# Low part of the layer-0 output split (`x1_lo`) moved from the Pool engine to the Vector engine

A Trainium2 kernel in raw Bass, reviewed for correctness before it was run.

## The reference

~~~python
import numpy as np
import jax
import jax.numpy as jnp
def _softmax(x, axis=-1):
    return jax.nn.softmax(x, axis=axis)
def _gelu(x):
    return jax.nn.gelu(x, approximate=True)
def _silu(x):
    return jax.nn.silu(x)
def _sigmoid(x):
    return jax.nn.sigmoid(x)
def _layernorm(x, axis=-1, eps=1e-05):
    m = jnp.mean(x, axis=axis, keepdims=True)
    v = jnp.var(x, axis=axis, keepdims=True)
    return (x - m) / jnp.sqrt(v + eps)
def _scatter_add(tgt, idx, src, axis=0):
    return tgt.at[idx].add(src)
def _segment_sum(src, seg, n):
    return jax.ops.segment_sum(src, seg, n)
kernel_name = 'mk_adj_resnorm_d2_adj_r2_602e7c'
def setup_inputs(seed: int=0):
    np.random.seed(seed)
    _w = jnp.asarray
    def _rec_inputs():
        import jax
        import jax.numpy as jnp
        _gk = jax.random.key(seed)
        x = -0.0002928 + 1 * jax.random.normal(jax.random.fold_in(_gk, 1), (8, 1024, 128), jnp.float32)
        _w = (1.0 + jnp.arange(1024, dtype=jnp.float32)) ** (-0.5)
        _w = _w / _w.mean()
        _pij = jnp.clip(0.0078125 * _w[:, None] * _w[None, :], 0.0, 1.0)
        _a = jax.random.uniform(jax.random.fold_in(_gk, 2), (8, 1024, 1024)) < _pij
        _a = jnp.logical_or(_a, jnp.swapaxes(_a, -1, -2))
        _a = jnp.logical_or(_a, jnp.eye(1024, dtype=bool))
        _af = _a.astype(jnp.float32)
        _af = _af * jax.random.uniform(jax.random.fold_in(_gk, 3), (8, 1024, 1024), jnp.float32, 0.05, 5.22011)
        adj = _af
        return (x, adj)
    x, adj = _rec_inputs()
    def _L0_gnn_setup():
        import jax, jax.numpy as jnp
        import numpy as np
        NEG_SLOPE = -0.2
        MASK_VAL = -9000000000000000.0
        key = jax.random.key(seed)
        k1, k2, k3, k4 = jax.random.split(key, 4)
        B, N, F, O = (8, 1024, 128, 128)
        x = jax.random.normal(k1, (B, N, F), dtype=jnp.float32)
        adj = jax.random.normal(k2, (B, N, N), dtype=jnp.float32)
        bw = 1.414 * np.sqrt(6.0 / (F + O))
        W_a = jax.random.uniform(k3, (F, O), minval=-bw, maxval=bw, dtype=jnp.float32)
        bb = 1.414 * np.sqrt(6.0 / (1 + O))
        bias = jax.random.uniform(k4, (1, O), minval=-bb, maxval=bb, dtype=jnp.float32)
        return {'x': x, 'adj': adj, 'W_a': W_a, 'bias': bias}
    _L0_gnn_all = _L0_gnn_setup()
    _L0_gnn_in = {k: v for k, v in _L0_gnn_all.items() if k in ('W_a', 'bias')}
    del _L0_gnn_all
    def _L1_gnn_setup():
        import jax, jax.numpy as jnp
        import numpy as np
        key = jax.random.key(seed)
        k1, k2, k3, k4 = jax.random.split(key, 4)
        B, N, F_in, F_out = (8, 1024, 128, 128)
        x = jax.random.normal(k1, (B, N, F_in), dtype=jnp.float32)
        adj = jax.random.uniform(k2, (B, N, N), dtype=jnp.float32)
        stdv = 1.0 / np.sqrt(F_out)
        weight = jax.random.uniform(k3, (F_in, F_out), dtype=jnp.float32, minval=-stdv, maxval=stdv)
        bias = jax.random.uniform(k4, (F_out,), dtype=jnp.float32, minval=-stdv, maxval=stdv)
        return {'x': x, 'adj': adj, 'weight': weight, 'bias': bias}
    _L1_gnn_all = _L1_gnn_setup()
    _L1_gnn_in = {k: v for k, v in _L1_gnn_all.items() if k in ('weight', 'bias')}
    del _L1_gnn_all
    return {'x': x, 'adj': adj, 'L0_gnn_W_a': _L0_gnn_in['W_a'], 'L0_gnn_bias': _L0_gnn_in['bias'], 'L1_gnn_weight': _L1_gnn_in['weight'], 'L1_gnn_bias': _L1_gnn_in['bias']}
def reference(x, adj, L0_gnn_W_a, L0_gnn_bias, L1_gnn_weight, L1_gnn_bias):
    import jax
    import jax.numpy as jnp
    def _L0_gnn_ref(x, adj, W_a, bias):
        import jax, jax.numpy as jnp
        import numpy as np
        NEG_SLOPE = -0.2
        MASK_VAL = -9000000000000000.0
        Xp = jnp.einsum('bnf,fo->bno', x, W_a)
        A = jnp.einsum('bno,bmo->bnm', Xp, Xp)
        mag = jnp.linalg.norm(A, axis=2, keepdims=True)
        A = A / (mag * jnp.swapaxes(mag, 1, 2))
        e = jnp.where(A >= 0, A, NEG_SLOPE * A)
        att = jnp.where(adj > 0, e, MASK_VAL)
        att = jax.nn.softmax(att, axis=2)
        h = jnp.einsum('bnm,bmf->bnf', att, x) + bias
        return jax.nn.elu(h)
    def _L1_gnn_ref(x, adj, weight, bias):
        import jax, jax.numpy as jnp
        import numpy as np
        support = jnp.einsum('bni,io->bno', x, weight)
        out = jnp.einsum('bnm,bmo->bno', adj, support)
        return out + bias
    x = _layernorm(x + _L0_gnn_ref(x, adj, L0_gnn_W_a, L0_gnn_bias), axis=-1)
    x = _layernorm(x + _L1_gnn_ref(x, adj, L1_gnn_weight, L1_gnn_bias), axis=-1)
    return x
_drawn_inputs = setup_inputs
def setup_inputs(seed=0):
    import zlib
    import numpy as np
    out = dict(_drawn_inputs(seed))
    spreads = {}
    factors = {'L0_gnn_W_a': 200.0, 'L1_gnn_bias': 7.665}
    for name, (base, spread) in spreads.items():
        noise = np.random.default_rng([zlib.crc32(name.encode()), seed]).standard_normal(out[name].shape)
        drawn = base * np.exp(spread * noise) if base else spread * noise
        out[name] = jnp.asarray(drawn.astype(out[name].dtype))
    for name, factor in factors.items():
        out[name] = (out[name] * factor).astype(out[name].dtype)
    return out
~~~

## The kernel before

This version passed the check below.

Parts that the change does not touch are left out, as marked.

~~~python
from contextlib import ExitStack
import concourse.bass as bass
from concourse import mybir
F32 = mybir.dt.float32
F32R = mybir.dt.float32r
BF16 = mybir.dt.bfloat16
ALU = mybir.AluOpType
ACT = mybir.ActivationFunctionType
P = 128
SLOPE = -0.2
MASKED = -2.0 ** 126
TOP = 3.0e38
EPS = 1e-5
OLD, NEXT, OWN = "old", "next", "own"
class Step:
    def __init__(self, j, parity, old=True, next=True, own=True):
        self.j, self.parity, self.old, self.next, self.own = j, parity, old, next, own
class Ring:
    BANKS = 4
    def __init__(self, plan):
        self.plan = plan
        self.first = [item for part, item in plan if part == NEXT]
# ... lines 23 to 40 left out
def gnn_kernel(nc, x, adj, w_a, bias0, weight, bias1, out):
    B, N, F = x.shape
    T = N // P
    HT = T // 2
    HN = N // 2
    QT = T // 4
    QN = N // 4
    CH = 2
    NCH = T // CH
# ... lines 50 to 63 left out
    with ExitStack() as ctx:
        def sb(name, shape, dt=F32):
            return ctx.enter_context(nc.sbuf_tensor(name, shape, dt))
        def psum(name, shape, dt=F32):
            return ctx.enter_context(nc.psum_tensor(name, shape, dt))
        def sem(name):
            return ctx.enter_context(nc.semaphore(name))
# ... lines 71 to 88 left out
        y = sb("y", [P, T, F])
        x1_hi = sb("x1_hi", [P, T, F], F32R)
        x1_lo = sb("x1_lo", [P, T, F], F32R)
        z = sb("z", [P, T, F])
        stats = sb("stats", [P, T, 6])
# ... lines 94 to 138 left out
        stat1_ready, rstd1_ready = sem("stat1_ready"), sem("rstd1_ready")
        x1_ready, x1hi_ready, x1lo_ready = sem("x1_ready"), sem("x1hi_ready"), sem("x1lo_ready")
        z_ready = sem("z_ready")
        stat2_ready, rstd2_ready = sem("stat2_ready"), sem("rstd2_ready")
# ... lines 143 to 148 left out
        def steps(eng, one_step):
# ... lines 150 to 154 left out
            one_step(Step(B, B % 2, next=False, own=False))
        met = {"sp": sem("met_sp"), "pool": sem("met_pool"), "dve": sem("met_dve")}
        def hold(eng, name):
            eng.sem_inc(met[name], 1)
# ... lines 159 to 223 left out
        def _(pe):
            def opened(step, item):
                turn = ring.turn(step, item)
                if step is not None and step.old or turn > 0:
                    pe.wait_ge(bank_free[ring.bank(step, item)], turn)
                return banks[:, ring.bank(step, item)]
            def transposes(dst, tiles):
                for t, tile in enumerate(tiles):
                    mm = pe.transpose(dst[:, t * P:(t + 1) * P], tile, ident[:])
                mm.then_inc(ring_full, 1)
# ... lines 234 to 271 left out
            def scores(st, i, j):
                if i == 0:
                    pe.wait_ge(xs_split, j + 1)
                rows = slice(i * P, (i + 1) * P)
                for hf in range(2):
                    cols = slice(hf * HN, (hf + 1) * HN)
                    if st.old or i > 0:
                        pe.wait_ge((negv_half, negv_ready)[hf], j * T + i)
# ... lines 280 to 305 left out
            def aggregate(st, j, q):
                if q == 0:
                    pe.wait_ge(x1lo_ready, j * 2 + 2)
                wait_taken(pe, st, ("adjT", q * QT + QT - 1, 0), ("adjT", q * QT + QT - 1, 1))
                if q >= 1:
                    pe.wait_ge(ut_ready, j * 4 + q)
                split_product(u_ps, (x1_hi, x1_lo), (adj_hi[:, q % 2], adj_lo[:, q % 2])).then_inc(u_full, 1)
            def project(st, j, half):
                dst = opened(st, ("w", half))
# ... lines 315 to 329 left out
            def one_step(st):
                j, old, own, next = st.j, st.old, st.own, st.next
                for i in range(T):
                    if own:
                        scores(st, i, j)
                    if i == 1 and old:
                        transpose_h(st, j - 1, 3)
                    if i == 6 and own:
                        transpose_h(st, j, 1)
                    if own and i > 0:
                        transpose_p(st, i - 1, j)
                    if i == 0:
# ... lines 342 to 346 left out
                        if next:
                            for g in range(2):
                                prep_xT(st, j + 1, 1 - st.parity, g)
                    if i == 1 and next:
                        for g in range(2):
                            prep_xp(st, g)
                    if i == 2 and next:
                        prep_gram(st)
                        for g in range(2):
                            prep_xpT(st, g)
                    if i == 3:
# ... lines 358 to 360 left out
                        if own:
                            attend(st, 0, j, old)
                    if i == 4 and own:
                        transpose_h(st, j, 0)
                    if i == 6 and old:
                        project(st, j - 1, 0)
                    if 4 <= i < T - 1:
# ... lines 368 to 376 left out
                                prep_xsT(st, j + 1)
                        if own:
                            for t in range(2 * i - 6, 2 * i - 4):
                                transpose_adj(st, t)
                    if i == 7:
                        if old:
                            aggregate(st, j - 1, 3)
                            project(st, j - 1, 1)
                        if own:
                            attend(st, 2, j, True)
            steps(pe, one_step)
        @block.scalar
        def _(act):
            def take(step, item, dst):
                src = wait_full(act, step, item)
                nc.scalar.copy(dst, tiles_of(src, HT)).then_inc(freed(step, item), 1)
            def take_hi(step, item, dst):
                src = wait_full(act, step, item)
                nc.scalar.copy(dst, src if item[0] == "xsT" else tiles_of(src, HT)).then_inc(hi_ready, 1)
            def take_p(st, i, j, any_before):
                q = i // QT
                if i % QT == 0 and (any_before or q >= 2):
                    act.wait_ge(h_full, j * 4 + (q - 1))
                for g in range(2):
                    take_hi(st, ("pT", i, g), p_place(p_hi, i, g))
            def take_adj(st, i):
                if not st.old:
                    return
                if i % QT == 0 and i >= HT:
                    act.wait_ge(u_full, (st.j - 1) * 4 + (i // QT - 1))
                for g in range(2):
                    take_hi(st, ("adjT", i, g), p_place(adj_hi, i, g))
            def take_h(j, q):
                act.wait_ge(h_full, j * 4 + (q + 1))
                nc.scalar.copy(h_t[:, q % 2], h_ps).then_inc(ht_ready, 1)
            def take_u(j, q):
                act.wait_ge(u_full, j * 4 + (q + 1))
                nc.scalar.copy(u_t[:, (q % 2) * QN:(q % 2 + 1) * QN], u_ps).then_inc(ut_ready, 1)
            def take_gram(j):
                act.wait_ge(gram_full, j + 1)
                nc.scalar.copy(gram[:], gram_ps).then_inc(gram_ready, 1)
            def prep_xT(step, g):
                take(step, ("xT", g), xp_t[:, g * HT:(g + 1) * HT, :])
            def prep_xp(step, g):
                take(step, ("xp", g), xp[:, g * HT:(g + 1) * HT, :])
            def prep_xpT(step, g):
                take(step, ("xpT", g), xp_t[:, g * HT:(g + 1) * HT, :])
            def prep_xsT(step, parity):
                for g in range(2):
                    take_hi(step, ("xsT", g), xs_hi[:, parity, g * HN:(g + 1) * HN])
            def high_x(j, g, parity, any_before):
                if any_before:
                    if g == 0:
                        act.wait_ge(h_full, j * 4)
                    act.wait_ge(x_used, (j - 1) * 2 + (g + 1))
                tiles = slice(g * HT, (g + 1) * HT)
                nc.scalar.copy(x_hi[:, tiles], x_nat[:, parity, tiles]).then_inc(xhi_ready, 1)
            def store_norm(j):
                act.wait_ge(shift_ready, j + 1)
                for r in range(HT):
                    last = nc.scalar.activation(z[:, r, :], z[:, r, :], ACT.Identity, scale=rstd2[:, r:r + 1],
                                                bias=shift[:, r:r + 1])
                last.then_inc(out_ready[0], 1)
            def high_x1(j, g):
                act.wait_ge(x1_ready, j * 2 + (g + 1))
                tiles = slice(g * HT, (g + 1) * HT)
                nc.scalar.copy(x1_hi[:, tiles], y[:, tiles]).then_inc(x1hi_ready, 1)
            def exp_of_h(st, g):
                wait_taken(act, st, ("h", 2 * g), ("h", 2 * g + 1))
                nc.scalar.activation(exp_h[:], y[:, g * HT:(g + 1) * HT], ACT.Exp).then_inc(exph_ready, 1)
            prep_xT(None, 0)
            prep_xT(None, 1)
            prep_xp(None, 0)
            prep_xp(None, 1)
            prep_xpT(None, 0)
            prep_xpT(None, 1)
            take_gram(0)
            prep_xsT(None, 0)
            def one_step(st):
                j, old, own, next = st.j, st.old, st.own, st.next
                def exponentials(i):
                    if own:
                        act.wait_ge(negv_ready, j * T + i + 1)
                        nc.scalar.activation(score[:, i % 2], score[:, i % 2], ACT.Exp, scale=-1.0,
                                             bias=neg_max[:, st.parity, i:i + 1],
                                             accum_out=total[:, st.parity, i:i + 1]).then_inc(p_ready, 1)
                for i in range(T):
                    if own:
                        for hf in range(2):
                            act.wait_ge(score_full, j * (2 * T) + (2 * i + hf + 1))
                            nc.scalar.activation(score[:, i % 2, hf * HN:(hf + 1) * HN], s_ps[:, hf], ACT.Relu,
                                                 scale=SLOPE - 1.0).then_inc(relu_ready, 1)
                    if i == 0:
                        if old:
                            take_p(st, T - 1, j - 1, True)
                            take_adj(st, 0)
                        exponentials(i)
                        if old:
                            take_h(j - 1, 3)
                        if next:
                            for g in range(2):
                                prep_xT(st, g)
                    if i == 1:
                        if own:
                            take_p(st, 0, j, old)
                        if old:
                            exp_of_h(st, 1)
                        if own:
                            high_x(j, 0, st.parity, old)
                        if next:
                            for g in range(2):
                                prep_xp(st, g)
                        exponentials(i)
                    if i == 2:
                        if own:
                            high_x(j, 1, st.parity, old)
                            take_p(st, 1, j, old)
                        if next:
                            take_gram(j + 1)
                            for g in range(2):
                                prep_xpT(st, g)
                        exponentials(i)
                    if i == 3:
                        if own:
                            take_p(st, 2, j, old)
                        if old:
                            high_x1(j - 1, 0)
                        take_adj(st, 1)
                        exponentials(i)
                        if own:
                            take_h(j, 0)
                        if old:
                            high_x1(j - 1, 1)
                    if i >= 4:
                        if own:
                            take_p(st, i - 1, j, old)
                        if i < T - 1:
                            exponentials(i)
                        if old and own:
                            take_u(j - 1, i - 4)
                        if i == T - 1:
                            exponentials(i)
                    if i == 5:
                        if own:
                            take_h(j, 1)
                        if next:
                            prep_xsT(st, 1 - st.parity)
                    if 4 <= i < T - 1:
                        take_adj(st, 2 * i - 6)
                        if i == 6 and own:
                            exp_of_h(st, 0)
                        take_adj(st, 2 * i - 5)
                    if i >= 4 and old and not own:
                        take_u(j - 1, i - 4)
                    if i == 7:
                        if old:
                            store_norm(j - 1)
                        if own:
                            take_h(j, 2)
            steps(act, one_step)
        @block.gpsimd
        def _(pool):
            nc.gpsimd.memset(neg_half[:], -0.5).then_inc(setup, 1)
            nc.gpsimd.memset(ident[:], 0.0).then_inc(setup, 1)
            pool.wait_ge(setup, 2)
            nc.gpsimd.affine_select(out=ident[:], in_=ident[:], compare_op=ALU.not_equal, fill=1.0, base=0,
                                    pattern=[[-1, P]], channel_multiplier=1).then_inc(setup, 1)
            pool.wait_ge(const_in, 64)
            def scale_xp(step, j):
                wait_taken(pool, step, ("y", 1))
                nc.gpsimd.tensor_tensor(rmag[:], magsq[:], neg_half[:], ALU.pow).then_inc(rmag_ready, 1)
                pool.wait_ge(rmag_ready, j + 1)
                nc.gpsimd.tensor_tensor(xp[:], xp[:], rmag[:].unsqueeze(2).broadcast_to([P, T, F]), ALU.mult
                                        ).then_inc(xs_ready, 1)
            def inverse_std(stat_count, sems, counts, layer, tiles):
                stat_ready, eps_ready, done = sems
                mean_var, inv = ((mv, rstd), (mv2, rstd2))[layer]
                pool.wait_ge(stat_ready, stat_count)
                hold(pool, "pool")
                nc.gpsimd.tensor_scalar(var_eps[:, layer, tiles], mean_var[:, tiles, 1], EPS, 1.0, ALU.add, ALU.mult
                                        ).then_inc(eps_ready, 1)
                pool.wait_ge(eps_ready, counts)
                nc.gpsimd.tensor_tensor(inv[:, tiles], var_eps[:, layer, tiles], neg_half[:, tiles], ALU.pow
                                        ).then_inc(done, 1)
            def inverse_std0(j):
                inverse_std(j * 2 + 2, (stat1_ready, eps1_ready, rstd1_ready), j + 1, 0, slice(0, T))
            def inverse_std1(j, g):
                inverse_std(j * 2 + (g + 1), (stat2_ready, eps2_ready, rstd2_ready), j * 2 + (g + 1), 1,
                            slice(g * HT, (g + 1) * HT))
            def shift_of_norm(j):
                nc.gpsimd.tensor_scalar(neg_mean[:], mv2[:, 0:HT, 0], -1.0, 0.0, ALU.mult, ALU.add
                                        ).then_inc(mean_negated, 1)
                pool.wait_ge(mean_negated, j + 1)
                pool.wait_ge(rstd2_ready, j * 2 + 1)
                nc.gpsimd.tensor_tensor(shift[:], neg_mean[:], rstd2[:, 0:HT], ALU.mult).then_inc(shift_ready, 1)
            def low_x(j, g, parity):
                pool.wait_ge(xhi_ready, j * 2 + (g + 1))
                tiles = slice(g * HT, (g + 1) * HT)
                nc.gpsimd.tensor_tensor(x_lo[:, tiles], x_nat[:, parity, tiles], x_hi[:, tiles].bitcast(F32),
                                        ALU.subtract).then_inc(xlo_ready, 1)
            def low_x1(j, g):
                pool.wait_ge(x1hi_ready, j * 2 + (g + 1))
                tiles = slice(g * HT, (g + 1) * HT)
                nc.gpsimd.tensor_tensor(x1_lo[:, tiles], y[:, tiles], x1_hi[:, tiles].bitcast(F32), ALU.subtract
                                        ).then_inc(x1lo_ready, 1)
            def start_z(j, g):
                pool.wait_ge(out_done[g], (j + 1) * 16)
                hold(pool, "pool")
                tiles = slice(g * HT, (g + 1) * HT)
                nc.gpsimd.tensor_tensor(z[:, tiles], y[:, tiles], b1_sb[:].unsqueeze(1).broadcast_to([P, HT, F]),
                                        ALU.add).then_inc(z_ready, 1)
            scale_xp(None, 0)
            def one_step(st):
                j = st.j
                for i in range(T):
                    if st.own:
                        pool.wait_ge(mask_ready, j * T + i + 1)
                        for hf in range(2):
                            pool.wait_ge(relu_ready, j * (2 * T) + (2 * i + hf + 1))
                            cols = slice(hf * HN, (hf + 1) * HN)
                            nc.gpsimd.tensor_tensor(score[:, i % 2, cols], score[:, i % 2, cols],
                                                    maskadd[:, i % 2, cols], ALU.add).then_inc(lrelu_ready, 1)
                    if i == 1 and st.own:
                        low_x(j, 0, st.parity)
                    if i == 2:
                        if st.own:
                            low_x(j, 1, st.parity)
                        if st.old:
                            inverse_std0(j - 1)
                    if i == 3 and st.old:
                        low_x1(j - 1, 0)
                        low_x1(j - 1, 1)
                    if i == 4:
                        if st.old:
                            start_z(j - 1, 0)
                        if st.next:
                            scale_xp(st, j + 1)
                    if i == 5 and st.old:
                        start_z(j - 1, 1)
                    if i == 7 and st.old:
                        inverse_std1(j - 1, 0)
                        shift_of_norm(j - 1)
                        inverse_std1(j - 1, 1)
            steps(pool, one_step)
        @block.vector
        def _(dve):
            def row_mask(j, parity, i):
                if i % CH == 0:
                    dve.wait_ge(adj_in[i // CH], (j + 1) * 16)
                nc.vector.tensor_scalar(maskadd[:, i % 2], adj_nat[:, parity, i // CH, i % CH], 0.0, MASKED,
                                        ALU.is_le, ALU.mult).then_inc(mask_ready, 1)
            def negate_and_max(st, i):
                low = (neg_part[:, i % 2:i % 2 + 1], neg_max[:, st.parity, i:i + 1])
                for hf in range(2):
                    cols = slice(hf * HN, (hf + 1) * HN)
                    dve.wait_ge(lrelu_ready, st.j * (2 * T) + (2 * i + hf + 1))
                    if hf == 1:
                        dve.wait_ge(negv_half, st.j * T + (i + 1))
                    hold(dve, "dve")
                    nc.vector.tensor_tensor_reduce(score[:, i % 2, cols], s_ps[:, hf], score[:, i % 2, cols],
                                                   -1.0, (TOP, low[0])[hf], ALU.add, ALU.min, low[hf]
                                                   ).then_inc((negv_half, negv_ready)[hf], 1)
            def take_lo(step, item, hi, lo):
                dve.wait_ge(hi_ready, split.number(step, item) + 1)
                src = banks[:, ring.bank(step, item)]
                if item[0] != "xsT":
                    src = tiles_of(src, HT)
                nc.vector.tensor_tensor(lo, src, hi.bitcast(F32), ALU.subtract).then_inc(freed(step, item), 1)
            def take_p(st, i):
                for g in range(2):
                    take_lo(st, ("pT", i, g), p_place(p_hi, i, g), p_place(p_lo, i, g))
            def take_adj(st, i):
                if st.old:
                    for g in range(2):
                        take_lo(st, ("adjT", i, g), p_place(adj_hi, i, g), p_place(adj_lo, i, g))
            def norm_squares(step):
                for g in range(2):
                    if g == 1:
                        wait_taken(dve, step, ("y", 0))
                        hold(dve, "dve")
                    src = wait_full(dve, step, ("y", g))
                    for t in range(HT):
                        r = g * HT + t
                        last = nc.vector.tensor_tensor_reduce(exp_h[:, t, :], src[:, t * F:(t + 1) * F], xp[:, r, :],
                                                              1.0, 0.0, ALU.mult, ALU.add, magsq[:, r:r + 1])
                    last.then_inc(freed(step, ("y", g)), 1)
            def split_xsT(step, parity):
                for g in range(2):
                    cols = slice(g * HN, (g + 1) * HN)
                    take_lo(step, ("xsT", g), xs_hi[:, parity, cols], xs_lo[:, parity, cols])
                wait_taken(dve, step, ("xsT", 1))
                dve.sem_inc(xs_split, 1)
            def statistics(src, mean_var, g, j, raw, done):
                tiles = range(g * HT, (g + 1) * HT)
                for r in tiles:
                    last = nc.vector.bn_stats(stats[:, r, :], src[:, r, :])
                last.then_inc(raw, 1)
                dve.wait_ge(raw, j * 2 + (g + 1))
                hold(dve, "dve")
                for r in tiles:
                    last = nc.vector.bn_aggr(mean_var[:, r, :], stats[:, r, :])
                last.then_inc(done, 1)
            def finish_attention(st, j, q, parity):
                dve.wait_ge(p_ready, j * T + (q + 1) * QT)
                tiles = slice(q * QT, (q + 1) * QT)
                nc.vector.reciprocal(rtotal[:, tiles], total[:, parity, tiles]).then_inc(rtotal_ready, 1)
                src = wait_full(dve, st, ("h", q))
                if q == 0 and st.old:
                    dve.wait_ge(z_ready, (j - 1) * 2 + 1)
                dve.wait_ge(rtotal_ready, j * 4 + (q + 1))
                for t in range(QT):
                    r = q * QT + t
                    last = nc.vector.scalar_tensor_tensor(y[:, r, :], src[:, t * F:(t + 1) * F], rtotal[:, r:r + 1],
                                                          b0_sb[:], ALU.mult, ALU.add)
                last.then_inc(freed(st, ("h", q)), 1)
            def add_residual0(j, g):
                tiles = slice(g * HT, (g + 1) * HT)
                dve.wait_ge(exph_ready, j * 2 + (g + 1))
                nc.vector.scalar_tensor_tensor(y[:, tiles], y[:, tiles], 0.0, x_hi[:, tiles].bitcast(F32), ALU.max,
                                               ALU.add).then_inc(high_added, 1)
                dve.wait_ge(high_added, j * 2 + (g + 1))
                nc.vector.tensor_tensor(y[:, tiles], y[:, tiles], x_lo[:, tiles].bitcast(F32), ALU.add
                                        ).then_inc(x_used, 1)
                dve.wait_ge(x_used, j * 2 + (g + 1))
                nc.vector.scalar_tensor_tensor(y[:, tiles], exp_h[:], 1.0, y[:, tiles], ALU.min, ALU.add
                                               ).then_inc(y_ready, 1)
            def statistics0(j, g):
                dve.wait_ge(y_ready, j * 2 + (g + 1))
                statistics(y, mv, g, j, half_stats1, stat1_ready)
            def layer_norm0(j, g):
                dve.wait_ge(rstd1_ready, j + 1)
                for r in range(g * HT, (g + 1) * HT):
                    last = nc.vector.tensor_scalar(y[:, r, :], y[:, r, :], mv[:, r, 0:1], rstd[:, r:r + 1],
                                                   ALU.subtract, ALU.mult)
                last.then_inc(x1_ready, 1)
            def finish_layer1(st, j, half):
                src = wait_full(dve, st, ("w", half))
                dve.wait_ge(z_ready, j * 2 + (half + 1))
                zh = z[:, half * HT:(half + 1) * HT, :]
                nc.vector.tensor_tensor(zh, tiles_of(src, HT), zh, ALU.add).then_inc(freed(st, ("w", half)), 1)
            def statistics1(st, j, half):
                wait_taken(dve, st, ("w", half))
                statistics(z, mv2, half, j, half_stats2, stat2_ready)
            def store_norm(j):
                dve.wait_ge(rstd2_ready, j * 2 + 2)
                for r in range(HT, T):
                    last = nc.vector.tensor_scalar(z[:, r, :], z[:, r, :], mv2[:, r, 0:1], rstd2[:, r:r + 1],
                                                   ALU.subtract, ALU.mult)
                last.then_inc(out_ready[1], 1)
            for half in range(2):
                nc.vector.memset(z[:, half * HT, 0:1], 0.0).then_inc(out_done[half], 16)
            dve.wait_ge(const_in, 64)
            norm_squares(None)
            row_mask(0, 0, 0)
            split_xsT(None, 0)
            def one_step(st):
                j, old, own, next = st.j, st.old, st.own, st.next
                for i in range(T):
                    if i == 0:
                        if old:
                            take_p(st, T - 1)
                        if own:
                            negate_and_max(st, i)
                            row_mask(j, st.parity, i + 1)
                        if old:
                            finish_attention(st, j - 1, 2, 1 - st.parity)
                            take_adj(st, 0)
                            add_residual0(j - 1, 0)
                    if i == 1:
                        if old:
                            finish_attention(st, j - 1, 3, 1 - st.parity)
                        if own:
                            take_p(st, 0)
                            negate_and_max(st, i)
                            row_mask(j, st.parity, i + 1)
                        if old:
                            add_residual0(j - 1, 1)
                    if i == 2:
                        if own:
                            take_p(st, 1)
                            negate_and_max(st, i)
                        if old:
                            statistics0(j - 1, 0)
                            statistics0(j - 1, 1)
                        if own:
                            row_mask(j, st.parity, i + 1)
                    if i == 3:
                        if own:
                            take_p(st, 2)
                        if next:
                            norm_squares(st)
                        if old:
                            layer_norm0(j - 1, 0)
                        if own:
                            negate_and_max(st, i)
                        if old:
                            layer_norm0(j - 1, 1)
                        if own:
                            row_mask(j, st.parity, i + 1)
                        take_adj(st, 1)
                    if i == 4:
                        if own:
                            row_mask(j, st.parity, i + 1)
                            take_p(st, 3)
                            finish_attention(st, j, 0, st.parity)
                            negate_and_max(st, i)
                        take_adj(st, 2)
                        take_adj(st, 3)
                    if i == 5:
                        if own:
                            row_mask(j, st.parity, i + 1)
                            take_p(st, 4)
                            negate_and_max(st, i)
                        if next:
                            split_xsT(st, 1 - st.parity)
                        take_adj(st, 4)
                        take_adj(st, 5)
                    if i == 6:
                        if own:
                            row_mask(j, st.parity, i + 1)
                            finish_attention(st, j, 1, st.parity)
                            take_p(st, 5)
                            negate_and_max(st, i)
                        if old:
                            finish_layer1(st, j - 1, 0)
                        take_adj(st, 6)
                        take_adj(st, 7)
                        if old:
                            statistics1(st, j - 1, 0)
                    if i == 7:
                        if own:
                            take_p(st, 6)
                            negate_and_max(st, i)
                        if old:
                            finish_layer1(st, j - 1, 1)
                            statistics1(st, j - 1, 1)
                        if next:
                            row_mask(j + 1, 1 - st.parity, 0)
                        if old:
                            store_norm(j - 1)
            steps(dve, one_step)
_INS = ["x", "adj", "L0_gnn_W_a", "L0_gnn_bias", "L1_gnn_weight", "L1_gnn_bias"]
_OUTS = [((8, 1024, 128), "float32")]
def kernel(**inputs):
    import numpy as _np
    import concourse.bacc as _bacc
    from concourse import mybir as _mybir
    from concourse.bass_utils import run_bass_kernel_spmd as _run
    nc = _bacc.Bacc("TRN2", target_bir_lowering=False, num_devices=1)
    arrays, args = {}, []
    for name in _INS:
        a = _np.ascontiguousarray(inputs[name])
        arrays[f"in_{name}_dram"] = a
        args.append(nc.dram_tensor(f"in_{name}_dram", a.shape, _mybir.dt.from_np(a.dtype), kind="ExternalInput").ap())
    for i, (shape, dtype) in enumerate(_OUTS):
        dt = _mybir.dt.from_np(_np.dtype(dtype))
        args.append(nc.dram_tensor(f"out_{i}_dram", shape, dt, kind="ExternalOutput").ap())
    gnn_kernel(nc, *args)
    r = _run(nc, [arrays], core_ids=[0])
    return r.results[0]["out_0_dram"]
~~~

## The change

The layer-0 result in `y` is split into `x1_hi` and `x1_lo` for the second layer's aggregation. This version takes the subtraction that makes `x1_lo` off the Pool engine, where a two-input elementwise operation is slow, and runs it on the Vector engine at the end of trip 3. It keeps the same wait on `x1hi_ready` and the same increments of `x1lo_ready`, so TensorE's `aggregate` is unchanged. Pool gets shorter trips and can reach `start_z` and `scale_xp` sooner.

~~~diff
--- before.py
+++ after.py
@@ -573,13 +573,8 @@
                 pool.wait_ge(xhi_ready, j * 2 + (g + 1))
                 tiles = slice(g * HT, (g + 1) * HT)
                 nc.gpsimd.tensor_tensor(x_lo[:, tiles], x_nat[:, parity, tiles], x_hi[:, tiles].bitcast(F32),
                                         ALU.subtract).then_inc(xlo_ready, 1)
-            def low_x1(j, g):
-                pool.wait_ge(x1hi_ready, j * 2 + (g + 1))
-                tiles = slice(g * HT, (g + 1) * HT)
-                nc.gpsimd.tensor_tensor(x1_lo[:, tiles], y[:, tiles], x1_hi[:, tiles].bitcast(F32), ALU.subtract
-                                        ).then_inc(x1lo_ready, 1)
             def start_z(j, g):
                 pool.wait_ge(out_done[g], (j + 1) * 16)
                 hold(pool, "pool")
                 tiles = slice(g * HT, (g + 1) * HT)
@@ -602,11 +597,8 @@
                         if st.own:
                             low_x(j, 1, st.parity)
                         if st.old:
                             inverse_std0(j - 1)
-                    if i == 3 and st.old:
-                        low_x1(j - 1, 0)
-                        low_x1(j - 1, 1)
                     if i == 4:
                         if st.old:
                             start_z(j - 1, 0)
                         if st.next:
@@ -708,8 +700,13 @@
                 for r in range(g * HT, (g + 1) * HT):
                     last = nc.vector.tensor_scalar(y[:, r, :], y[:, r, :], mv[:, r, 0:1], rstd[:, r:r + 1],
                                                    ALU.subtract, ALU.mult)
                 last.then_inc(x1_ready, 1)
+            def low_x1(j, g):
+                dve.wait_ge(x1hi_ready, j * 2 + (g + 1))
+                tiles = slice(g * HT, (g + 1) * HT)
+                nc.vector.tensor_tensor(x1_lo[:, tiles], y[:, tiles], x1_hi[:, tiles].bitcast(F32), ALU.subtract
+                                        ).then_inc(x1lo_ready, 1)
             def finish_layer1(st, j, half):
                 src = wait_full(dve, st, ("w", half))
                 dve.wait_ge(z_ready, j * 2 + (half + 1))
                 zh = z[:, half * HT:(half + 1) * HT, :]
@@ -773,8 +770,11 @@
                             layer_norm0(j - 1, 1)
                         if own:
                             row_mask(j, st.parity, i + 1)
                         take_adj(st, 1)
+                        if old:
+                            low_x1(j - 1, 0)
+                            low_x1(j - 1, 1)
                     if i == 4:
                         if own:
                             row_mask(j, st.parity, i + 1)
                             take_p(st, 3)
~~~

## The check

The check is the build for the chip, then a run in the instruction-level simulator with its race detector on. The run must end, and the outputs must be finite and agree with the reference within bounds. The ways it can end:

A. it passes
B. a data race: two accesses to the same memory (SBUF, PSUM or DRAM) that nothing orders, a PSUM bank conflict among them
C. a semaphore race: a wait that different increments can meet, or an increment or clear that is not ordered with a wait and can change what the wait sees
D. deadlock or hang: instructions wait on each other for ever, whether the build finds the cycle, the simulator stops, or the run times out
E. NaN or inf turns up in an output or on the way
F. wrong values: finite, but they differ from the reference by more than the check allows
G. a read of memory that was never written or still holds another tile's data, or an access out of bounds
H. the build refuses the kernel: no space, an operand or instruction that the hardware rules do not allow, or a check of the builder such as low-precision accumulation
I. the chip stops the program with an error

## The review, before the run

**`x1lo_ready` counts.** Two increments per graph before and after. `aggregate` waits `j * 2 + 2`. Safe.

**`x1_lo` reuse.** DVE overwrites it while TensorE's last `aggregate` of the previous graph could still read it. `low_x1` waits for `x1hi_ready`. ACT increments that in `high_x1`, after its own earlier `take_u(j, 3)` waited on `u_full`. The order carries over. Safe.

**`low_x1` reading `y` and `x1_hi`.** `layer_norm0` increments `x1_ready`, ACT waits on it and increments `x1hi_ready`, and DVE waits on that. This closes the same-engine read-after-write too. The next writer of `y` is `finish_attention(st, j, 0, ...)`, behind its wait on `rtotal_ready`, which its own `reciprocal` raises, issued after `low_x1` on the same DVE queue. Safe.

**Deadlock.** DVE now stops at the end of trip 3 until ACT runs `high_x1(j - 1, 1)`. ACT comes there after `exponentials(3)` and `take_h(j, 0)`. Those need `negate_and_max` of row 3 and the earlier `take_p` calls, all issued on DVE before `low_x1`. TensorE's `attend(st, 0, ...)` needs nothing that DVE issues later. No cycle found.

**Shapes and dtypes.** The operands are unchanged and all lie in SBUF from partition 0, so DVE can take them.

**What the removed Pool code also ordered.** Pool still reads `y` in `start_z`: `nc.gpsimd.tensor_tensor(z[:, tiles], y[:, tiles], b1_sb...`. Its own wait is `pool.wait_ge(out_done[g], (j + 1) * 16)`, which concerns only the earlier output store from `z`. Nothing in `start_z` waits on `x1_ready`. Before the change, Pool ran `low_x1(j - 1, 0)` and `low_x1(j - 1, 1)` in trip 3. Their `x1hi_ready` waits placed Pool after both `layer_norm0` halves. Those waits are gone from Pool.

*Steps with `own` true.* At i == 4 Pool waits `mask_ready >= j * T + 5`, which is the mask of row 4. DVE issues that `row_mask(j, st.parity, i + 1)` at i == 3, after `layer_norm0(j - 1, 1)`. DVE completes in order, as every `last.then_inc` in this kernel assumes, so `start_z` is still ordered in steps 1 to 7, though only by accident.

*The final step, `Step(B, B % 2, next=False, own=False)`.* The whole `if st.own` block is skipped, so Pool waits on neither `mask_ready` nor `relu_ready`. `scale_xp` is skipped too. With B = 8, Pool's sequence is `inverse_std0(7)`, then `start_z(7, 0)`, `start_z(7, 1)`.

`inverse_std0(7)` waits on `stat1_ready >= 16` and `eps1_ready >= 8`, and its last instruction increments `rstd1_ready` to 8. `start_z(7, 0)` then waits `out_done[0] >= 128`. That is 16 from the setup memset plus seven stores, graphs 0 to 6. The store of graph 6 is released by step 7, and it says nothing about graph 7's normalisation.

On DVE, `layer_norm0(7, 0)` starts on `rstd1_ready >= 8`, the increment Pool has just made. It rewrites `y[:, 0:4]` in place, and `layer_norm0(7, 1)` rewrites `y[:, 4:8]`. Pool reads the same tiles in `start_z` with no semaphore path from these writes. `hold(pool, "pool")` touches only Pool's own `met` counter in the code shown. Both engines are released at the same moment, so the accesses are unordered and also likely to overlap in time.

DVE's later `z_ready` wait in `finish_layer1` orders Pool before DVE's use of `z`. It does nothing for `y`. If the detector let this pass, graph 7's residual would hold partly unnormalised values.

**Least trusted place:** `start_z` in the drain step, reading `y` against `layer_norm0`. A `pool.wait_ge(x1_ready, j * 2 + (g + 1))` in `start_z` would restore the order.

**Other Pool work.** `inverse_std1` waits on `stat2_ready`, and `shift_of_norm` follows it on Pool behind its own waits. Neither relied on `x1hi_ready`.

Chances: A 5%, B 87%, C 1%, D 2%, E 0.5%, F 3%, G 0.5%, H 0.7%, I 0.3%.

Forecast: B

## The result

The version failed with a data race.

~~~text
RaceCondition: Single-core race (core 0)
WRITE(y) without proper synchronization with prior op READ(y) which is Pool instruction #241, but this WRITE is only synchronized with Pool instructions through #240.
Prior Instruction I-4063 :  PL TensorTensor out=[dt.float32@z_set:[[1024, 128], [1, 512]]] in=[dt.float32@y_set:[[1024, 128], [1, 512]], dt.float32@b1_sb_set:[[128, 128], [0, 4], [1, 128]]] op=AluOpType.add  update:S[z_ready]++1
Current Instruction I-5392 : DVE TensorScalarPtr wait:S[rstd1_ready]>=8 out=[dt.float32@y_set:[[1024, 128], [1, 128]]] in=[dt.float32@y_set:[[1024, 128], [1, 128]], dt.float32@mv_set:[[16, 128], [1, 1]], dt.float32@rstd_set:[[8, 128], [1, 1]]] op0=AluOpType.subtract reverse0=False op1=AluOpType.mult reverse1=False apply_transpose=False is_tensor_scalar_addr=False is_scalar_tensor_tensor=False is_tensor_tensor_scan=False negate_second_output=False 
~~~

## The repair

A later version passed the same check. Against the failing version:

~~~diff
--- before.py
+++ after.py
@@ -571,18 +571,19 @@
                 nc.gpsimd.tensor_tensor(shift[:], neg_mean[:], rstd2[:, 0:HT], ALU.mult).then_inc(shift_ready, 1)
             def low_x(j, g, parity):
                 pool.wait_ge(xhi_ready, j * 2 + (g + 1))
                 tiles = slice(g * HT, (g + 1) * HT)
                 nc.gpsimd.tensor_tensor(x_lo[:, tiles], x_nat[:, parity, tiles], x_hi[:, tiles].bitcast(F32),
                                         ALU.subtract).then_inc(xlo_ready, 1)
             def start_z(j, g):
                 pool.wait_ge(out_done[g], (j + 1) * 16)
                 hold(pool, "pool")
+                pool.wait_ge(x1_ready, j * 2 + (g + 1))
                 tiles = slice(g * HT, (g + 1) * HT)
                 nc.gpsimd.tensor_tensor(z[:, tiles], y[:, tiles], b1_sb[:].unsqueeze(1).broadcast_to([P, HT, F]),
                                         ALU.add).then_inc(z_ready, 1)
             scale_xp(None, 0)
             def one_step(st):
                 j = st.j
                 for i in range(T):
                     if st.own:
                         pool.wait_ge(mask_ready, j * T + i + 1)
~~~

## Why

**The fault.** `start_z` reads `y` on Pool: `nc.gpsimd.tensor_tensor(z[:, tiles], y[:, tiles], b1_sb...`. It must see the `y` that DVE's `layer_norm0` has rewritten in place. Apart from `hold`, whose shown part touches only Pool's own `met` counter, its only wait is `pool.wait_ge(out_done[g], (j + 1) * 16)`, which concerns the previous store out of `z` and says nothing of `y`.

Before the change, Pool ran `low_x1(j - 1, 0)` and `low_x1(j - 1, 1)` at `i == 3`, ahead of `start_z`. Each began with `pool.wait_ge(x1hi_ready, j * 2 + (g + 1))`. ACT raises `x1hi_ready` only after waiting on `x1_ready`, which `layer_norm0` raises. Those waits therefore also put `start_z` behind both normalised halves. The change moved them to DVE, and Pool lost that path.

**Why the last step fails.** In steps 1 to 7 `own` is true, and Pool waits `mask_ready >= j * T + 5` at `i == 4`. One increment comes from the `row_mask` before the steps. Trips 0 to 3 of step 0 add four more, giving 5, and each further step adds 8. The increment that reaches `j * T + 5` is the fourth that step j issues, in trip 3 after `layer_norm0(j - 1, 1)`, so with DVE completing in order `start_z` is still ordered.

In `Step(B, B % 2, next=False, own=False)` that block is skipped. Pool runs `inverse_std0(7)`, then `start_z(7, 0)`, with nothing between them that depends on DVE's normalisation.

DVE's `layer_norm0` waits `rstd1_ready >= j + 1`. The message shows `wait:S[rstd1_ready]>=8`, so j is 7, which occurs only in that last step. No race with a smaller value is reported, which fits the `mask_ready` order in the earlier steps.

The prior operation is a Pool add of `y` and `b1_sb` over 512 elements per partition. That is HT * F = 4 * 128, with `update:S[z_ready]++1`, so it is a `start_z`. The write is known to follow Pool only through #240, while the read is #241. This fits #240 being the `pow` that increments `rstd1_ready` and #241 being the `start_z` after it.

The message states the conflict as a write after an unordered read. The order the code needs is the reverse, the read after the write.

**The repair.** It is one line, `pool.wait_ge(x1_ready, j * 2 + (g + 1))` in `start_z`. For graph 7 the values are 15 and 16, reached by the last instruction of each `layer_norm0` half. Pool now reads each half only after it is written, so the line cures the data dependence and does not merely quiet the detector.

It adds no cycle. `layer_norm0` needs `rstd1_ready`, which Pool raises at `i == 2`. In steps with `own`, the `negate_and_max` before the second half needs `lrelu_ready` of row 3, which Pool raises at `i == 3`. Both come before `start_z` on Pool. The repaired version passed.

Nothing else in the repair diff changes. The moved `low_x1` stays on DVE, so the subtraction there was not the fault.

**Not settled.** The message prints no offsets, so which halves of `y` met is not shown. The Pool numbers were not counted out, because part of the code is left out. The size of the error in graph 7's output was not run.

## On a chip

It could also do harm on a chip: Pool could add the bias to rows of graph 7's `y` not yet normalised, or normalised only in part, and the output would then be wrong, with nothing in the code shown to report it. This rests on the code and on the Trainium skill's page "Trainium Architecture — The Big Picture", which says that engines run in parallel, synchronise only through semaphores, and that unsynchronised access to the same memory is a real hazard. No chip run is shown.

## The review in hindsight

The review named the fault, the step and the later repair. What decided it was asking what the removed Pool code also ordered: "Those waits are gone from Pool." It then checked each kind of step separately. It found the `mask_ready` path when `own` is true and no path when `own` is false. The value 8 in the tool's message places the race in the last step, which agrees with that split.

One sentence claims too much: "Both engines are released at the same moment". Pool issues the `rstd1_ready` increment itself and is then held, in the code shown, only by `out_done[0]`. When graph 6's store lands is not shown, so the overlap in time was not established. The missing order, which is what the detector tests, did not depend on it.

## What to carry to other kernels

When an operation moves from one engine to another, its waits move too. List every later instruction on the old engine that relied on them, and give each one a wait for its own operands. Then trace the first and last steps of a software pipeline separately, because a wait inside a conditional such as `if st.own` may be the only thing that still keeps the order in the steady state.
